# A change to a kernel

A Trainium2 kernel in Tile. Each change is traced through the code before it is run; then its result is given, and at the end why.

## The kernel

This version passes the check below. Parts that the changes do not touch are left out, as marked.

~~~python
from contextlib import ExitStack
import numpy as np
import concourse.bass as bass
import concourse.tile as tile
from concourse import mybir
from concourse.masks import make_identity
from concourse._compat import with_exitstack
F32 = mybir.dt.float32
F32R = mybir.dt.float32r
BF16 = mybir.dt.bfloat16
I32 = mybir.dt.int32
AF = mybir.ActivationFunctionType
ALU = mybir.AluOpType
AX = mybir.AxisListType
PSUM = bass.MemoryType.PSUM
DRAM = bass.MemoryType.DRAM
P = 128
T = 512
D = 256
NT = T // P
EPS = 1e-5
NEG = -1.0e30
SEG = {0: 0, 3: 512, 1: 640, 2: 1024}
CHUNKS = ((0,), (3, 1), (2,))
PW = 1280
def weave(*tasks):
    live = [[0, n, i, g] for i, (n, g) in enumerate(tasks)]
    while live:
        live.sort(key=lambda t: (t[0] / t[1], t[2]))
        try:
            next(live[0][3])
            live[0][0] += 1
        except StopIteration:
            live.pop(0)
@with_exitstack
def sandwich(ctx: ExitStack, tc: tile.TileContext, a, out, NB):
    nc = tc.nc
    const = ctx.enter_context(tc.tile_pool(name="const", bufs=1))
    dram = ctx.enter_context(tc.tile_pool(name="dram", bufs=1, space=DRAM))
    def f32(ap):
        return ap.bitcast(F32)
    ident = const.tile([P, P], F32, name="ident")
    make_identity(nc, ident)
    identb = const.tile([P, P], BF16, name="identb")
    nc.vector.tensor_copy(identb, ident)
    maskf = const.tile([P, P], F32, name="maskf")
    nc.gpsimd.memset(maskf, 0.0)
    nc.gpsimd.affine_select(maskf, maskf, pattern=[[-1, P]], compare_op=ALU.is_ge, fill=NEG,
                            base=0, channel_multiplier=1)
    maskb = const.tile([P, P], BF16, name="maskb")
    nc.vector.tensor_copy(maskb, maskf)
    mhalf = const.tile([P, NT], F32, name="mhalf")
    nc.gpsimd.memset(mhalf, -0.5)
    xmid = [dram.tile([T, D], F32, name=f"xmid{b}") for b in range(NB)]
    def rnd(dst, src):
        nc.gpsimd.tensor_scalar(dst, src, 1.0, 0.0, op0=ALU.mult, op1=ALU.add)
    def sub(dst, x, hi):
        nc.vector.tensor_tensor(dst, x, f32(hi), op=ALU.subtract)
    def tok(p):
        return p.rearrange("p (t d) -> p t d", d=D)
    def load_x(wk, src, name, bufs):
        x = wk.tile([P, NT, D], F32, tag="x", name=name, bufs=bufs)
        nc.sync.dma_start(x, src.rearrange("(t p) d -> p t d", p=P))
        return x
    def layernorm(wk, src, dst):
        st = wk.tile([P, NT, 6], F32, tag="lnst", name="lnst", bufs=3)
        mv = wk.tile([P, NT, 2], F32, tag="lnmv", name="lnmv", bufs=3)
        rs = wk.tile([P, NT], F32, tag="lnrs", name="lnrs", bufs=3)
        for t in range(NT):
            nc.vector.bn_stats(st[:, t, :], src[:, t, :])
        for t in range(NT):
            nc.vector.bn_aggr(mv[:, t, :], st[:, t, :])
        nc.gpsimd.tensor_scalar(rs, mv[:, :, 1], EPS, 0.0, op0=ALU.add, op1=ALU.add)
        nc.gpsimd.tensor_tensor(rs, rs, mhalf, op=ALU.pow)
        nm = wk.tile([P, NT], F32, tag="lnnm", name="lnnm", bufs=3)
        nc.vector.scalar_tensor_tensor(nm, mv[:, :, 0], -1.0, rs, op0=ALU.mult, op1=ALU.mult)
        for t in range(NT):
            nc.gpsimd.tensor_scalar(dst[:, t, :], src[:, t, :], rs[:, t:t + 1], nm[:, t:t + 1],
                                    op0=ALU.mult, op1=ALU.add)
    def mm3(out_, terms):
        n = len(terms)
        for i, (s, m) in enumerate(terms):
            nc.tensor.matmul(out_, s, m, start=(i == 0), stop=(i == n - 1))
    def terms_T(W, w, X):
        (Wh, Wl), (Xh, Xl) = W, X
        r = []
        for c in range(Wh.shape[1]):
            r += [(Wh[:, c, w], Xh[:, c, :]), (Wh[:, c, w], Xl[:, c, :]), (Wl[:, c, w], Xh[:, c, :])]
        return r
    def terms_tok(W, w, X, t):
        (Wh, Wl), (Xh, Xl) = W, X
        k = slice(t * P, (t + 1) * P)
        r = []
        for c in range(Wh.shape[1]):
            r += [(Xh[:, c, k], Wh[:, c, w]), (Xh[:, c, k], Wl[:, c, w]), (Xl[:, c, k], Wh[:, c, w])]
        return r
    ALLD = slice(0, D)
    def split_chunk(stage, hi, lo, src, dequant):
        n = hi.shape[-1]
        if dequant is None:
            w = stage.tile([P, 512], F32, tag="wst", name="wst", bufs=2)
            nc.sync.dma_start(w[:, :n], src)
        else:
            wi = stage.tile([P, 512], I32, tag="wsi", name="wsi", bufs=2)
            nc.sync.dma_start(wi[:, :n], src)
            w = stage.tile([P, 512], F32, tag="wst", name="wst", bufs=2)
            nc.gpsimd.tensor_scalar(w[:, :n], wi[:, :n], dequant, 0.0, op0=ALU.mult, op1=ALU.add)
        nc.scalar.activation(hi, w[:, :n], AF.Copy)
        sub(lo, w[:, :n], hi)
    def resident(pool, stage, name, shape, src, dequant=None):
        hi = pool.tile(shape, F32R, name=name + "_h", bufs=1)
        lo = pool.tile(shape, F32R, name=name + "_l", bufs=1)
        for c in range(shape[1]):
            for n0 in range(0, shape[2], 512):
                cols = slice(n0, min(n0 + 512, shape[2]))
                split_chunk(stage, hi[:, c, cols], lo[:, c, cols], src[:, c, cols], dequant)
        return hi, lo
    def causal(pt):
        for o, st_ in ((0, 640), (512, 512)):
            v = pt[:, o:o + st_ + P]
            ap = bass.AP(tensor=v.tensor, offset=v.offset, ap=[v.ap[0], [st_, 2], [1, P]])
            nc.gpsimd.affine_select(ap, ap, pattern=[[0, 2], [1, P]], compare_op=ALU.is_ge, fill=0.0,
                                    base=0, channel_multiplier=-1)
    def load_const(pool, stage, name, shape, src):
        s = stage.tile(shape, F32, tag="cst" + name, name="cst", bufs=1)
        nc.sync.dma_start(s, src)
        r = pool.tile(shape, F32R, name=name, bufs=1)
        nc.vector.tensor_copy(r, s)
        return r
    def make_helpers(wk, ps, nmm):
        def bank(tag, bufs, name):
            return ps.tile([P, 512], F32, tag=tag, name=name, bufs=bufs)
        def mmb(name):
            return bank("mm", nmm, name)
        def transposed(xn):
            for c in range(2):
                pt = mmb("ptr")
                for t in range(NT):
                    nc.tensor.transpose(pt[:, t * P:(t + 1) * P], xn[:, t, c * P:(c + 1) * P], ident)
                yield c, pt
        def split_T(xn, tag):
            h = wk.tile([P, 2, T], F32R, tag=tag + "h", name=tag + "h", bufs=1)
            l = wk.tile([P, 2, T], F32R, tag=tag + "l", name=tag + "l", bufs=1)
            for c, pt in transposed(xn):
                nc.scalar.activation(h[:, c, :], pt, AF.Copy)
                sub(l[:, c, :], pt, h[:, c, :])
            return h, l
        def recip_rows(den, H):
            pd = mmb("pden")
            for t in range(NT):
                nc.tensor.transpose(pd[:, t * H:(t + 1) * H], den[:, t * P:(t + 1) * P], ident[:H, :H])
            rc = wk.tile([P, NT, H], F32, tag="rc", name="rc", bufs=2)
            nc.vector.reciprocal(rc, pd[:, :NT * H].rearrange("p (t h) -> p t h", h=H))
            rhl = wk.tile([P, NT, 2, H], F32R, tag="rhl", name="rhl", bufs=2)
            nc.vector.tensor_copy(rhl[:, :, 0, :], rc)
            sub(rhl[:, :, 1, :], rc, rhl[:, :, 0, :])
            pr = mmb("prec")
            for t in range(NT):
                nc.tensor.transpose(pr[:2 * H, t * P:(t + 1) * P], f32(rhl[:, t]).rearrange("p i h -> p (i h)"), ident)
            R = wk.tile([2 * H, T], F32R, tag="R", name="R", bufs=1)
            nc.scalar.activation(R, pr[:2 * H, :], AF.Copy)
            return R
        return bank, mmb, transposed, split_T, recip_rows
    pre = {}
    def prepare(stage, name, src, piece):
        C, N = src.shape[1], src.shape[2]
        res = []
        for c0, c1, n0, n1 in piece:
            d = dram.tile([P, 2, c1 - c0, n1 - n0], F32, name=f"{name}_{c0}_{n0}")
            for c in range(c0, c1):
                for m in range(n0, n1, 512):
                    w = min(512, n1 - m)
                    hl = stage.tile([P, 2, 512], F32R, tag="phl", name="phl", bufs=2)
                    split_chunk(stage, hl[:, 0, :w], hl[:, 1, :w], src[:, c, m:m + w], None)
                    nc.sync.dma_start(d[:, :, c - c0, m - n0:m - n0 + w], f32(hl[:, :, :w]))
                    yield
            res.append(d)
        pre[name] = res
    wff = [dram.tile([P, 2, 768], F32, name=f"wff{f}") for f in range(6)]
    def prepare_ffn(stage):
        for k, (n, sc) in enumerate((("wg", 1.0), ("wu", 1.0), ("wd", 0.5))):
            src = a[n]
            for i in range(3):
                wi = stage.tile([P, 512], I32, tag="wsi", name="wsi", bufs=2)
# ... lines 185 to 188 left out
                w = stage.tile([P, 512], F32, tag="wst", name="wst", bufs=2)
                nc.gpsimd.tensor_scalar(w, wi, 1.0 / 127.0, sc, op0=ALU.mult, op1=ALU.mult)
                hl = stage.tile([P, 2, 512], F32R, tag="phl", name="phl", bufs=2)
# ... lines 192 to 201 left out
    def prepare_all(stage):
# ... lines 203 to 206 left out
        for n in ("wr", "wkk", "wvv"):
            yield from prepare(stage, n, a[n], [(0, 2, 0, D)])
    with ExitStack() as c1:
        wp = c1.enter_context(tc.tile_pool(name="w0", bufs=1))
        stage = c1.enter_context(tc.tile_pool(name="s0", bufs=2))
        wk = c1.enter_context(tc.tile_pool(name="k0", bufs=2))
        ps = c1.enter_context(tc.tile_pool(name="ps0", bufs=1, space=PSUM))
        bank, mmb, transposed, split_T, recip_rows = make_helpers(wk, ps, 3)
        xs = {}
        xs[0] = load_x(wk, a["x"][0], "x0", 3)
        Wq = resident(wp, stage, "wq0", [P, 2, D], a["wq0"])
        Wk = resident(wp, stage, "wk0", [P, 2, D], a["wk0"])
        bqk = wp.tile([P, 2, 2], F32, name="bqk")
        nc.sync.dma_start(bqk, a["bqk"])
        cos = wp.tile([P, 1, T], F32, name="cos")
        sin = wp.tile([P, 1, T], F32, name="sin")
# ... lines 223 to 225 left out
        def bias_rows(name):
            s = stage.tile([1, D], F32, tag="bst", name="bst", bufs=1)
            nc.sync.dma_start(s, a[name])
            h = stage.tile([1, D], F32R, tag="bsh", name="bsh", bufs=1)
            l = stage.tile([1, D], F32R, tag="bsl", name="bsl", bufs=1)
            nc.vector.tensor_copy(h, s)
            sub(l, s, h)
            r = wp.tile([2, D], F32R, name=name)
            nc.sync.dma_start(f32(r[0:1, :]), f32(h))
            nc.sync.dma_start(f32(r[1:2, :]), f32(l))
            return r
        bv, bo = bias_rows("bv"), bias_rows("bo")
        Wo = resident(wp, stage, "wo0", [P, 2, D], a["wo0"])
        sel0 = load_const(wp, stage, "sel0", [32, 2, P], a["sel0"])
        onesf = wp.tile([2, T], F32, name="onesf")
        nc.gpsimd.memset(onesf, 1.0)
        one2 = wp.tile([2, P], F32R, name="one2")
        nc.vector.tensor_copy(one2, onesf[:, :P])
        ST = [wp.tile([P, 2, 4, T], F32R, name=f"st{i}") for i in range(2)]
        for i in range(2):
# ... lines 246 to 248 left out
        V0 = [wp.tile([P, NT, 288], F32, name=f"v0_{i}") for i in range(2)]
        for i in range(2):
            nc.gpsimd.memset(V0[i], 1.0)
        X, ZS, dens, ycs = {}, {}, {}, {}
        def sP(b):
            if b not in xs:
                xs[b] = load_x(wk, a["x"][b], f"x{b}", 3)
            yield
            xn = wk.tile([P, NT, D], F32, tag="xn", name="xn", bufs=1)
            layernorm(wk, xs[b], xn)
            X[b] = split_T(xn, "xa")
            yield
        def sV(b):
            for g in range(2):
                p = mmb("pv")
                for j in range(2):
                    mm3(p[:, j * D:(j + 1) * D], terms_tok(Wv, ALLD, X[b], 2 * g + j) + [(one2, bv)])
                    yield
                nc.vector.tensor_copy(V0[b % 2][:, 2 * g:2 * g + 2, 0:272].rearrange("p t (h d) -> p t h d", d=17)[:, :, :, 0:16],
                                      p.rearrange("p (t h d) -> p t h d", t=2, d=16))
        def sA(b, u):
            z = wk.tile([P, 2, T], F32, tag="z", name="z", bufs=1)
            for i, W in enumerate((Wq, Wk)):
                p = mmb("pq")
                mm3(p, terms_T(W, slice(u * P, u * P + P), X[b]))
                nc.scalar.activation(z[:, i, :], p, AF.Identity, bias=bqk[:, i, u:u + 1])
                yield
            zr = wk.tile([P, 2, T], F32, tag="zr", name="zr", bufs=1)
            zp = z.rearrange("(i two) q t -> i two q t", two=2)
            zrp = zr.rearrange("(i two) q t -> i two q t", two=2)
            nc.sync.dma_start(zrp[:, 0], zp[:, 1])
            nc.sync.dma_start(zrp[:, 1], zp[:, 0])
            nc.vector.tensor_tensor(z, z, cos.to_broadcast([P, 2, T]), op=ALU.mult)
            nc.gpsimd.tensor_tensor(zr, zr, sin.to_broadcast([P, 2, T]), op=ALU.mult)
            nc.vector.tensor_tensor(z, z, zr, op=ALU.add)
            yield
            Z = wk.tile([P, 4, T], F32R, tag="Z", name="Z", bufs=1)
            rnd(Z[:, 1:3, :], z)
            sub(Z[:, 0:4:3, :], z, Z[:, 1:3, :])
            ZS[b, u] = Z
            yield
        def sS(b, u):
            S, Z = ST[u], ZS.pop((b, u))
# ... lines 292 to 299 left out
        def sB(b, u):
            S = ST[u]
            mx = wk.tile([P, NT, 8], F32, tag="mx", name="mx")
# ... lines 303 to 315 left out
            nm = wk.tile([P, NT, 8, 2], F32R, tag="nm", name="nm")
# ... lines 317 to 322 left out
            mr = wk.tile([16, T], F32R, tag="mr", name="mr", bufs=1)
# ... lines 324 to 328 left out
        def sC(b, u):
            S = ST[u]
            for g in range(2):
                pav = bank("av", 2, "pav")
                for jj in range(4):
                    j = 4 * g + jj
                    s, r = j // 2, 64 * (j % 2)
                    pt = wk.tile([P, PW], F32, tag="pt", name="pt", bufs=2)
                    for kbs in CHUNKS:
                        p = bank("sc", 3, "psT")
                        o = 0
                        for kb in kbs:
                            n = T - kb * P
                            nc.tensor.matmul(p[:, o:o + n], S[r:r + 50, 1, s, kb * P:(kb + 1) * P],
                                             S[r:r + 50, 0, s, kb * P:], start=True, stop=True)
                            o += n
                        o0 = SEG[kbs[0]]
                        nc.scalar.activation(pt[:, o0:o0 + o], p[:, :o], AF.Exp, scale=0.25)
                    causal(pt)
                    yield
                    for kb in range(NT):
                        n = T - kb * P
                        nc.tensor.matmul(pav[32 * jj:32 * jj + 32, kb * P:], V0[b % 2][:, kb, 17 * (8 * u + j):17 * (8 * u + j) + 32],
                                         pt[:, SEG[kb]:SEG[kb] + n], start=(kb == 0), stop=(kb == NT - 1))
                        yield
                w = 2 * u + g
                if w == 0:
                    dens[b] = wk.tile([16, T], F32, tag="den", name="den", bufs=1)
                    ycs[b] = wk.tile([P, 2, T], F32, tag="yc", name="yc", bufs=1)
                yu = wk.tile([P, T], F32, tag="yu", name="yu")
                nc.scalar.activation(yu, pav, AF.Copy)
                nc.sync.dma_start(dens[b][4 * w:4 * w + 4, :], yu.rearrange("(g r) t -> g r t", r=32)[:, 16, :])
                for jj in range(4):
                    r0 = 64 * g + 16 * jj
                    nc.sync.dma_start(ycs[b][r0:r0 + 16, u, :], yu[32 * jj:32 * jj + 16, :])
        def residual(b, y):
            layernorm(wk, y, y)
            nc.vector.tensor_tensor(xs[b], xs[b], y, op=ALU.add)
        def out_tok(y, half, W, Yhl, extra, name):
            for g in range(2):
                p = mmb(name)
                for j in range(2):
                    mm3(p[:, j * D:(j + 1) * D], terms_tok(W, ALLD, Yhl, 2 * g + j) + extra)
                    yield
                yg = y[:, 2 * g:2 * g + 2, :]
                if half == 0:
                    nc.scalar.activation(yg, tok(p), AF.Copy)
                else:
                    nc.vector.tensor_tensor(yg, yg, tok(p), op=ALU.add)
        def sD(b):
            R = recip_rows(dens[b], 16)
            yc = ycs[b]
            yh = wk.tile([P, 2, T], F32R, tag="yh", name="yh", bufs=1)
            yl = wk.tile([P, 2, T], F32R, tag="yl", name="yl", bufs=1)
            yield
            for u in range(2):
                pb = mmb("pb")
                nc.tensor.matmul(pb, sel0[:, u, :], R, start=True, stop=True)
                nc.vector.tensor_tensor(yc[:, u, :], yc[:, u, :], pb, op=ALU.mult)
            rnd(yh, yc)
            sub(yl, yc, yh)
            yield
            y = wk.tile([P, NT, D], F32, tag="yres", name="yres", bufs=1)
            yield from out_tok(y, 0, Wo, (yh, yl), [(one2, bo)], "po")
            residual(b, y)
            yield
        FX, FH = {}, {}
        def sF0(b):
            xn = wk.tile([P, NT, D], F32, tag="xn", name="xn", bufs=1)
            layernorm(wk, xs[b], xn)
            FX[b] = split_T(xn, "xf")
            yield
        def sF1(b, half):
            hh = wk.tile([P, 3, T], F32R, tag="hh", name="hh", bufs=1)
            hl = wk.tile([P, 3, T], F32R, tag="hl", name="hl", bufs=1)
            if half == 0:
                FH[b] = wk.tile([P, NT, D], F32, tag="yres", name="yres", bufs=1)
            wd = []
            for k in range(3):
                W = wk.tile([P, 2, 512], F32R, tag="wgu", name="wgu", bufs=2)
                nc.sync.dma_start(f32(W), wff[3 * half + k][:, :, 0:512])
                W2 = wk.tile([P, 2, D], F32R, tag="wd", name="wd", bufs=4)
                nc.sync.dma_start(f32(W2), wff[3 * half + k][:, :, 512:768])
                def part(o):
                    return tuple(W[:, i, o:o + 256].rearrange("p (c n) -> p c n", c=2) for i in range(2))
# ... lines 414 to 420 left out
                th = wk.tile([P, T], F32, tag="th", name="th")
# ... lines 422 to 434 left out
            if half == 1:
                residual(b, FH.pop(b))
                nc.sync.dma_start(xmid[b].rearrange("(t p) d -> p t d", p=P), xs[b])
                yield
        def chain(*gens):
            for g in gens:
                yield from g
# ... lines 442 to 447 left out
        for _ in prepare_ffn(stage):
# ... lines 449 to 470 left out
        for _ in prep:
            pass
    with ExitStack() as c2:
        wp = c2.enter_context(tc.tile_pool(name="w1", bufs=1))
        wk = c2.enter_context(tc.tile_pool(name="k1", bufs=2))
        ps = c2.enter_context(tc.tile_pool(name="ps1", bufs=1, space=PSUM))
        bank, mmb, transposed, split_T, recip_rows = make_helpers(wk, ps, 3)
        def fetch(pool, src, tag=None, name=None, bufs=1):
            t = pool.tile(list(src.shape), F32R, tag=tag or name, name=name, bufs=bufs)
            nc.sync.dma_start(f32(t), src)
            return t[:, 0], t[:, 1]
        Wq = fetch(wp, pre["wq1"][0], name="wq1")
        Wk = fetch(wp, pre["wk1"][0], name="wk1")
        mu = wp.tile([P, 2, 2], F32, name="mu")
        nc.sync.dma_start(mu, a["mu"])
        sf = wk.tile([P, T], F32, tag="yn", name="self")
        nc.sync.dma_start(sf[:8, :2 * P], a["sel1"].rearrange("k w m -> k (w m)"))
        sel1 = wp.tile([8, 2, P], F32R, name="sel1")
        nc.vector.tensor_copy(sel1.rearrange("k w m -> k (w m)"), sf[:8, :2 * P])
        V1h = [wp.tile([P, NT, 4, 66], F32R, name=f"v1h{i}") for i in range(2)]
        V1l = [wp.tile([P, NT, 4, 64], F32R, name=f"v1l{i}") for i in range(2)]
        for i in range(2):
            nc.gpsimd.memset(f32(V1h[i][:, :, :, 64:65]), 1.0)
            nc.gpsimd.memset(f32(V1h[i][:, :, :, 65:66]), 0.0)
        xs, X, QK, dens, yus, ys, Y = {}, {}, {}, {}, {}, {}, {}
        def sP(b):
            xs[b] = load_x(wk, xmid[b], f"x{b}", 2)
            yield
            xn = wk.tile([P, NT, D], F32, tag="t4", name="xn", bufs=3)
            layernorm(wk, xs[b], xn)
            X[b] = split_T(xn, "xa")
            yield
        def sV(b, q):
            W = fetch(wk, pre["wv1"][q], tag="wvs", name="wvs", bufs=1)
            vh, vl = V1h[q % 2], V1l[q % 2]
            for g in range(2):
                p = mmb("pv")
                for j in range(2):
                    mm3(p[:, j * D:(j + 1) * D], terms_tok(W, ALLD, X[b], 2 * g + j))
                    yield
                pv = p.rearrange("p (t h d) -> p t h d", t=2, d=64)
                t2 = slice(2 * g, 2 * g + 2)
                nc.scalar.activation(vh[:, t2, :, 0:64], pv, AF.Copy)
                sub(vl[:, t2], pv, vh[:, t2, :, 0:64])
        def sA(b, pr):
            w = slice(pr * P, pr * P + P)
            HL = wk.tile([P, 3, T], F32R, tag="HL", name="HL", bufs=1)
            Q = wk.tile([P, 5, T], F32R, tag="QK", name="QK")
            p = mmb("pq")
            mm3(p, terms_T(Wq, w, X[b]))
            yield
            nc.scalar.activation(HL[:, 1, :], p, AF.Copy)
            sub(HL[:, 0, :], p, HL[:, 1, :])
            p = mmb("pk")
            mm3(p, terms_T(Wk, w, X[b]))
            yield
            nc.scalar.activation(HL[:, 2, :], p, AF.Copy)
            sub(Q[:, 4, :], p, HL[:, 2, :])
            lo, hi = slice(0, 64), slice(64, 128)
            nc.sync.dma_start(f32(Q[lo, 0:2, :]), f32(HL[lo, 1:3, :]))
            nc.sync.dma_start(f32(Q[hi, 0:2, :]), f32(HL[lo, 0:3:2, :]))
            nc.sync.dma_start(f32(Q[hi, 2:4, :]), f32(HL[hi, 1:3, :]))
            nc.sync.dma_start(f32(Q[lo, 2:4, :]), f32(HL[hi, 0:3:2, :]))
            QK[b, pr] = Q
            yield
        def sC(b, pr):
            Q = QK.pop((b, pr))
            q = pr // 2
            if pr % 2 == 0:
                dens[b, q] = wk.tile([4, T], F32, tag="den", name="den", bufs=2)
            vh, vl = V1h[(pr // 2) % 2], V1l[(pr // 2) % 2]
            for i in range(2):
                hd = 2 * (pr % 2) + i
                r = slice(64 * i, 64 * i + 64)
                pt = wk.tile([P, PW], F32, tag="pt", name="pt", bufs=2)
                ph = wk.tile([P, PW], F32R, tag="ph", name="ph", bufs=2)
                pl = wk.tile([P, PW], F32R, tag="pl", name="pl", bufs=2)
                for kbs in CHUNKS:
                    p = bank("sc", 3, "psT")
                    o = 0
                    for kb in kbs:
                        n = T - kb * P
                        kk = slice(kb * P, (kb + 1) * P)
                        nc.tensor.matmul(p[:, o:o + n], Q[:, 2 * i + 1, kk], Q[:, 2 * i, kb * P:],
                                         start=True, stop=False)
                        nc.tensor.matmul(p[:, o:o + n], Q[r, 4, kk], Q[r, 2 * i, kb * P:], start=False, stop=True)
                        o += n
                    o0 = SEG[kbs[0]]
                    nc.scalar.activation(pt[:, o0:o0 + o], p[:, :o], AF.Tanh, scale=0.125 / 50.0)
                    yield
                nc.scalar.activation(pt, pt, AF.Exp, scale=50.0)
                causal(pt)
                rnd(ph, pt)
                sub(pl, pt, ph)
                pav = bank("av", 2, "pav")
                for kb in range(NT):
                    n = T - kb * P
                    sg = slice(SEG[kb], SEG[kb] + n)
                    for k, (v, m, pp) in enumerate(((vh, 66, ph), (vl, 64, ph), (vh, 66, pl))):
                        nc.tensor.matmul(pav[:m, kb * P:], v[:, kb, hd, :m], pp[:, sg],
                                         start=(kb == 0 and k == 0), stop=(kb == NT - 1 and k == 2))
                    yield
                yu = wk.tile([66, T], F32, tag="yu", name="yu", bufs=8)
                nc.scalar.activation(yu, pav[:66, :], AF.Copy)
                nc.sync.dma_start(dens[b, q][hd:hd + 1, :], yu[64:65, :])
                yus[b, pr, i] = yu
        def sN(b, q):
            if q % 2 == 0:
                Y[b, q // 2] = tuple(wk.tile([P, 4, T], F32R, tag=n, name=n, bufs=1) for n in ("yh", "yl"))
            yh, yl = Y[b, q // 2]
            R = recip_rows(dens.pop((b, q)), 4)
            yield
            for i2 in range(2):
                pr = 2 * q + i2
                w = pr % 4
                pb = mmb("pb")
                nc.tensor.matmul(pb, sel1[:, i2, :], R, start=True, stop=True)
                yn = wk.tile([P, T], F32, tag="yn", name="yn")
                for i in range(2):
                    r = slice(64 * i, 64 * i + 64)
                    nc.vector.tensor_tensor(yn[r, :], yus.pop((b, pr, i))[0:64, :], pb[r, :], op=ALU.mult)
                rnd(yh[:, w, :], yn)
                sub(yl[:, w, :], yn, yh[:, w, :])
                yield
        def sO(b, half):
            W = fetch(wk, pre["wo1"][half], tag="wos", name="wos", bufs=1)
            yh, yl = Y.pop((b, half))
            if half == 0:
                ys[b] = wk.tile([P, NT, D], F32, tag="t4", name="yres", bufs=3)
            for g in range(2):
                p = mmb("po")
                for j in range(2):
                    mm3(p[:, j * D:(j + 1) * D], terms_tok(W, ALLD, (yh, yl), 2 * g + j))
                    yield
                yg = ys[b][:, 2 * g:2 * g + 2, :]
                if half == 0:
                    nc.scalar.activation(yg, tok(p), AF.Copy)
                else:
                    nc.vector.tensor_tensor(yg, yg, tok(p), op=ALU.add)
            if half == 1:
                residual(b, ys[b])
                yield
        def residual(b, y):
            layernorm(wk, y, y)
            nc.vector.tensor_tensor(xs[b], xs[b], y, op=ALU.add)
        def sR(b):
            xn = wk.tile([P, NT, D], F32, tag="t4", name="xn", bufs=3)
            layernorm(wk, xs[b], xn)
            yield
            xf = wk.tile([P, 2, T + 1], F32, tag="xf", name="xf", bufs=1)
            nc.gpsimd.memset(xf[:, :, 0:1], 0.0)
            for c, pt in transposed(xn):
                nc.scalar.activation(xf[:, c, 1:], pt, AF.Copy)
            dx = wk.tile([P, 2, T], F32, tag="t4", name="dx", bufs=3)
            nc.gpsimd.tensor_tensor(dx, xf[:, :, 1:], xf[:, :, :T], op=ALU.subtract)
            yield
            def mixed(i):
                h = wk.tile([P, 2, T], F32R, tag="mh", name="mh", bufs=1)
                l = wk.tile([P, 2, T], F32R, tag="ml", name="ml", bufs=1)
                for c in range(2):
                    z = wk.tile([P, T], F32, tag="yn", name="xz")
                    nc.vector.scalar_tensor_tensor(z, dx[:, c, :], mu[:, i, c:c + 1], xf[:, c, :T],
                                                   op0=ALU.mult, op1=ALU.add)
                    rnd(h[:, c, :], z)
                    sub(l[:, c, :], z, h[:, c, :])
                return h, l
            W = fetch(wk, pre["wr"][0], tag="wrs", name="wrs", bufs=1)
            m = mixed(0)
            yield
            r = wk.tile([P, NT, D], F32, tag="t4", name="rr", bufs=3)
            for g in range(2):
                p = mmb("pr")
                for j in range(2):
                    mm3(p[:, j * D:(j + 1) * D], terms_tok(W, ALLD, m, 2 * g + j))
                    yield
                nc.scalar.activation(r[:, 2 * g:2 * g + 2, :], tok(p), AF.Tanh, scale=0.5)
            nc.gpsimd.tensor_scalar(r, r, 0.5, 0.5, op0=ALU.mult, op1=ALU.add)
            W = fetch(wk, pre["wkk"][0], tag="wrs", name="wrs", bufs=1)
            m = mixed(1)
            yield
            kh = wk.tile([P, 2, T], F32R, tag="t4", name="kkh", bufs=3)
            kl = wk.tile([P, 2, T], F32R, tag="t4", name="kkl", bufs=3)
            for c in range(2):
                p = mmb("pkk")
                mm3(p, terms_T(W, slice(c * P, c * P + P), m))
                k = wk.tile([P, T], F32, tag="yn", name="kr")
                nc.scalar.activation(k, p, AF.Relu)
                nc.gpsimd.tensor_tensor(k, k, k, op=ALU.mult)
                rnd(kh[:, c, :], k)
                sub(kl[:, c, :], k, kh[:, c, :])
                yield
            W = fetch(wk, pre["wvv"][0], tag="wrs", name="wrs", bufs=1)
            for g in range(2):
                p = mmb("pvv")
                for j in range(2):
                    mm3(p[:, j * D:(j + 1) * D], terms_tok(W, ALLD, (kh, kl), 2 * g + j))
                    yield
                rg = r[:, 2 * g:2 * g + 2, :]
                nc.vector.tensor_tensor(rg, rg, tok(p), op=ALU.mult)
            residual(b, r)
            nc.sync.dma_start(out[b].rearrange("(t p) d -> p t d", p=P), xs[b])
            yield
        def pieces(gen, k, total):
            n = -(-total // k)
            def part(last):
                i = 0
                for _ in gen:
                    i += 1
                    yield
                    if i == n and not last:
                        return
            return [(n, part(i == k - 1)) for i in range(k)]
        todo = {}
        def at(n, *tasks):
            for i, t in enumerate(tasks):
                todo.setdefault(n + i, []).append(t)
        def chain(*gens):
            for g in gens:
                yield from g
        for b in range(NB):
            n = 8 * b
            for pr in range(8):
                at(n + pr, (14, sC(b, pr)))
                if pr < 7:
                    at(n + pr - 1, (3, sA(b, pr)))
            at(n - 1, (4, sV(b, 0)))
            for q in range(1, 4):
                at(n + 2 * q - 2, *pieces(sV(b, q), 2, 4))
            if b == 0:
                at(n - 2, (2, sP(0)))
            nxt = [sP(b + 1)] if b + 1 < NB else []
            at(n + 6, (5, chain(sA(b, 7), *nxt)))
            for q in range(4):
                at(n + 2 * q + 2, *pieces(sN(b, q), 2, 3))
            at(n + 5, (4, sO(b, 0)))
            at(n + 9, (5, sO(b, 1)))
            at(n + 10, *pieces(sR(b), 3, 16))
        for n in sorted(todo):
            weave(*todo[n])
def layout(inp):
    f = np.float32
    def kt(w):
        o, i = w.shape
# ... lines 714 to 734 left out
    r["mu"] = np.ascontiguousarray(
        np.stack([inp["L1_ffn_mu_r"], inp["L1_ffn_mu_k"]]).reshape(2, 2, P).transpose(2, 0, 1))
    theta = (f(1.0) / np.power(f(10000.0), np.arange(0, 16, 2, dtype=f) / f(16))).astype(f)
    ang = (np.arange(1, T + 1, dtype=f)[:, None] * theta[None, :]).astype(f).astype(np.float64)
    c, s = np.cos(ang).astype(f), np.sin(ang).astype(f)
    r["cos"] = np.ascontiguousarray(np.stack([c, c], -1).reshape(T, 16).T[None].repeat(8, 0).reshape(P, T))
    r["sin"] = np.ascontiguousarray(np.stack([-s, s], -1).reshape(T, 16).T[None].repeat(8, 0).reshape(P, T))
    sel0 = np.zeros((32, 2, P), f)
    sel1 = np.zeros((8, 2, P), f)
    for m in range(P):
        for w in range(2):
            sel0[8 * w + m // 16, w, m] = sel0[16 + 8 * w + m // 16, w, m] = 1.0
        for w in range(2):
            sel1[2 * w + m // 64, w, m] = sel1[4 + 2 * w + m // 64, w, m] = 1.0
    r["sel0"], r["sel1"] = sel0, sel1
    return r
def kernel(**inputs):
    import concourse.bacc as bacc
    from concourse.bass_utils import run_bass_kernel_spmd
    inp = {k: np.asarray(v) for k, v in inputs.items()}
    NB = inp["L0_attn_x"].shape[0]
    nc = bacc.Bacc("TRN2", target_bir_lowering=False, num_devices=1)
    arrays, aps = {}, {}
    for n, v in layout(inp).items():
        v = np.ascontiguousarray(v)
        arrays[f"in_{n}"] = v
        aps[n] = nc.dram_tensor(f"in_{n}", v.shape, mybir.dt.from_np(v.dtype), kind="ExternalInput").ap()
    out = nc.dram_tensor("out_0_dram", (NB, T, D), F32, kind="ExternalOutput").ap()
# ... lines 763 to 767 left out
~~~

## The check

Each version is built for the chip and then run in the instruction-level simulator with its race detector on. The run must end, and the outputs must be finite and agree with the reference within bounds. A version can fail by a data race, a semaphore race, a deadlock, NaN or inf, wrong values, a read of memory that it has not written, or a refusal by the build. The simulator fills memory that was never written with NaN and refuses most reads of bytes that still belong to an earlier tile. Tile gives a tile its slot at its first write; tiles of one tag take their slots in the order in which the code first writes them, while other ready work may be reordered; a deadlock over slots is found when the kernel is built.

## Change 1, to the kernel above

~~~diff
--- before.py
+++ after.py
@@ -20,9 +20,7 @@
 NT = T // P
 EPS = 1e-5
 NEG = -1.0e30
-SEG = {0: 0, 3: 512, 1: 640, 2: 1024}
 CHUNKS = ((0,), (3, 1), (2,))
-PW = 1280
 def weave(*tasks):
     live = [[0, n, i, g] for i, (n, g) in enumerate(tasks)]
     while live:
@@ -115,18 +113,11 @@
                 cols = slice(n0, min(n0 + 512, shape[2]))
                 split_chunk(stage, hi[:, c, cols], lo[:, c, cols], src[:, c, cols], dequant)
         return hi, lo
-    def causal(pt):
-        for o, st_ in ((0, 640), (512, 512)):
-            v = pt[:, o:o + st_ + P]
-            ap = bass.AP(tensor=v.tensor, offset=v.offset, ap=[v.ap[0], [st_, 2], [1, P]])
-            nc.gpsimd.affine_select(ap, ap, pattern=[[0, 2], [1, P]], compare_op=ALU.is_ge, fill=0.0,
-                                    base=0, channel_multiplier=-1)
-    def load_const(pool, stage, name, shape, src):
-        s = stage.tile(shape, F32, tag="cst" + name, name="cst", bufs=1)
-        nc.sync.dma_start(s, src)
-        r = pool.tile(shape, F32R, name=name, bufs=1)
-        nc.vector.tensor_copy(r, s)
-        return r
+    def causal(pt, kbs):
+        g, n = pt.shape[1], len(kbs)
+        ap = pt[:, :, 0:n * P].rearrange("p g (k c) -> p g k c", c=P)
+        nc.gpsimd.affine_select(ap, ap, pattern=[[0, g], [0, n], [1, P]], compare_op=ALU.is_ge, fill=0.0,
+                                base=0, channel_multiplier=-1)
     def make_helpers(wk, ps, nmm):
         def bank(tag, bufs, name):
             return ps.tile([P, 512], F32, tag=tag, name=name, bufs=bufs)
@@ -145,22 +136,7 @@
                 nc.scalar.activation(h[:, c, :], pt, AF.Copy)
                 sub(l[:, c, :], pt, h[:, c, :])
             return h, l
-        def recip_rows(den, H):
-            pd = mmb("pden")
-            for t in range(NT):
-                nc.tensor.transpose(pd[:, t * H:(t + 1) * H], den[:, t * P:(t + 1) * P], ident[:H, :H])
-            rc = wk.tile([P, NT, H], F32, tag="rc", name="rc", bufs=2)
-            nc.vector.reciprocal(rc, pd[:, :NT * H].rearrange("p (t h) -> p t h", h=H))
-            rhl = wk.tile([P, NT, 2, H], F32R, tag="rhl", name="rhl", bufs=2)
-            nc.vector.tensor_copy(rhl[:, :, 0, :], rc)
-            sub(rhl[:, :, 1, :], rc, rhl[:, :, 0, :])
-            pr = mmb("prec")
-            for t in range(NT):
-                nc.tensor.transpose(pr[:2 * H, t * P:(t + 1) * P], f32(rhl[:, t]).rearrange("p i h -> p (i h)"), ident)
-            R = wk.tile([2 * H, T], F32R, tag="R", name="R", bufs=1)
-            nc.scalar.activation(R, pr[:2 * H, :], AF.Copy)
-            return R
-        return bank, mmb, transposed, split_T, recip_rows
+        return bank, mmb, transposed, split_T
     pre = {}
     def prepare(stage, name, src, piece):
         C, N = src.shape[1], src.shape[2]
@@ -211,7 +187,7 @@
         stage = c1.enter_context(tc.tile_pool(name="s0", bufs=2))
         wk = c1.enter_context(tc.tile_pool(name="k0", bufs=2))
         ps = c1.enter_context(tc.tile_pool(name="ps0", bufs=1, space=PSUM))
-        bank, mmb, transposed, split_T, recip_rows = make_helpers(wk, ps, 3)
+        bank, mmb, transposed, split_T = make_helpers(wk, ps, 3)
         xs = {}
         xs[0] = load_x(wk, a["x"][0], "x0", 3)
         Wq = resident(wp, stage, "wq0", [P, 2, D], a["wq0"])
@@ -236,7 +212,6 @@
             return r
         bv, bo = bias_rows("bv"), bias_rows("bo")
         Wo = resident(wp, stage, "wo0", [P, 2, D], a["wo0"])
-        sel0 = load_const(wp, stage, "sel0", [32, 2, P], a["sel0"])
         onesf = wp.tile([2, T], F32, name="onesf")
         nc.gpsimd.memset(onesf, 1.0)
         one2 = wp.tile([2, P], F32R, name="one2")
@@ -249,7 +224,7 @@
         V0 = [wp.tile([P, NT, 288], F32, name=f"v0_{i}") for i in range(2)]
         for i in range(2):
             nc.gpsimd.memset(V0[i], 1.0)
-        X, ZS, dens, ycs = {}, {}, {}, {}
+        X, ZS, ytok = {}, {}, {}
         def sP(b):
             if b not in xs:
                 xs[b] = load_x(wk, a["x"][b], f"x{b}", 3)
@@ -330,11 +305,12 @@
             S = ST[u]
             for g in range(2):
                 pav = bank("av", 2, "pav")
-                for jj in range(4):
-                    j = 4 * g + jj
-                    s, r = j // 2, 64 * (j % 2)
-                    pt = wk.tile([P, PW], F32, tag="pt", name="pt", bufs=2)
-                    for kbs in CHUNKS:
+                for kbs in CHUNKS:
+                    W = sum(T - kb * P for kb in kbs)
+                    pt = wk.tile([P, 4, W], F32, tag="pt", name="pt", bufs=3)
+                    for jj in range(4):
+                        j = 4 * g + jj
+                        s, r = j // 2, 64 * (j % 2)
                         p = bank("sc", 3, "psT")
                         o = 0
                         for kb in kbs:
@@ -342,25 +318,33 @@
                             nc.tensor.matmul(p[:, o:o + n], S[r:r + 50, 1, s, kb * P:(kb + 1) * P],
                                              S[r:r + 50, 0, s, kb * P:], start=True, stop=True)
                             o += n
-                        o0 = SEG[kbs[0]]
-                        nc.scalar.activation(pt[:, o0:o0 + o], p[:, :o], AF.Exp, scale=0.25)
-                    causal(pt)
-                    yield
-                    for kb in range(NT):
+                        nc.scalar.activation(pt[:, jj, :], p[:, :W], AF.Exp, scale=0.25)
+                        yield
+                    causal(pt, kbs)
+                    o = 0
+                    for kb in kbs:
                         n = T - kb * P
-                        nc.tensor.matmul(pav[32 * jj:32 * jj + 32, kb * P:], V0[b % 2][:, kb, 17 * (8 * u + j):17 * (8 * u + j) + 32],
-                                         pt[:, SEG[kb]:SEG[kb] + n], start=(kb == 0), stop=(kb == NT - 1))
+                        for jj in range(4):
+                            h = 8 * u + 4 * g + jj
+                            nc.tensor.matmul(pav[32 * jj:32 * jj + 32, kb * P:], V0[b % 2][:, kb, 17 * h:17 * h + 32],
+                                             pt[:, jj, o:o + n], start=(kb == 0), stop=(kb == 2))
+                        o += n
                         yield
                 w = 2 * u + g
-                if w == 0:
-                    dens[b] = wk.tile([16, T], F32, tag="den", name="den", bufs=1)
-                    ycs[b] = wk.tile([P, 2, T], F32, tag="yc", name="yc", bufs=1)
                 yu = wk.tile([P, T], F32, tag="yu", name="yu")
                 nc.scalar.activation(yu, pav, AF.Copy)
-                nc.sync.dma_start(dens[b][4 * w:4 * w + 4, :], yu.rearrange("(g r) t -> g r t", r=32)[:, 16, :])
-                for jj in range(4):
-                    r0 = 64 * g + 16 * jj
-                    nc.sync.dma_start(ycs[b][r0:r0 + 16, u, :], yu[32 * jj:32 * jj + 16, :])
+                py = mmb("py")
+                for t in range(NT):
+                    nc.tensor.transpose(py[:, t * P:(t + 1) * P], yu[:, t * P:(t + 1) * P], ident)
+                pv = py.rearrange("p (t h e) -> p t h e", h=4, e=32)
+                rc = wk.tile([P, NT, 4, 1], F32, tag="rc", name="rc", bufs=2)
+                nc.vector.reciprocal(rc, pv[:, :, :, 16:17])
+                if w == 0:
+                    ytok[b] = wk.tile([P, NT, D], F32, tag="ytok", name="ytok", bufs=1)
+                yv = ytok[b].rearrange("p t (w h e) -> p t w h e", h=4, e=16)[:, :, w]
+                for t in range(NT):
+                    nc.vector.tensor_tensor(yv[:, t], pv[:, t, :, 0:16], rc[:, t].to_broadcast([P, 4, 16]), op=ALU.mult)
+                yield
         def residual(b, y):
             layernorm(wk, y, y)
             nc.vector.tensor_tensor(xs[b], xs[b], y, op=ALU.add)
@@ -376,20 +360,10 @@
                 else:
                     nc.vector.tensor_tensor(yg, yg, tok(p), op=ALU.add)
         def sD(b):
-            R = recip_rows(dens[b], 16)
-            yc = ycs[b]
-            yh = wk.tile([P, 2, T], F32R, tag="yh", name="yh", bufs=1)
-            yl = wk.tile([P, 2, T], F32R, tag="yl", name="yl", bufs=1)
-            yield
-            for u in range(2):
-                pb = mmb("pb")
-                nc.tensor.matmul(pb, sel0[:, u, :], R, start=True, stop=True)
-                nc.vector.tensor_tensor(yc[:, u, :], yc[:, u, :], pb, op=ALU.mult)
-            rnd(yh, yc)
-            sub(yl, yc, yh)
+            yhl = split_T(ytok.pop(b), "xf")
             yield
             y = wk.tile([P, NT, D], F32, tag="yres", name="yres", bufs=1)
-            yield from out_tok(y, 0, Wo, (yh, yl), [(one2, bo)], "po")
+            yield from out_tok(y, 0, Wo, yhl, [(one2, bo)], "po")
             residual(b, y)
             yield
         FX, FH = {}, {}
@@ -474,7 +448,7 @@
         wp = c2.enter_context(tc.tile_pool(name="w1", bufs=1))
         wk = c2.enter_context(tc.tile_pool(name="k1", bufs=2))
         ps = c2.enter_context(tc.tile_pool(name="ps1", bufs=1, space=PSUM))
-        bank, mmb, transposed, split_T, recip_rows = make_helpers(wk, ps, 3)
+        bank, mmb, transposed, split_T = make_helpers(wk, ps, 2)
         def fetch(pool, src, tag=None, name=None, bufs=1):
             t = pool.tile(list(src.shape), F32R, tag=tag or name, name=name, bufs=bufs)
             nc.sync.dma_start(f32(t), src)
@@ -487,14 +461,12 @@
         nc.sync.dma_start(sf[:8, :2 * P], a["sel1"].rearrange("k w m -> k (w m)"))
         sel1 = wp.tile([8, 2, P], F32R, name="sel1")
         nc.vector.tensor_copy(sel1.rearrange("k w m -> k (w m)"), sf[:8, :2 * P])
-        V1h = [wp.tile([P, NT, 4, 66], F32R, name=f"v1h{i}") for i in range(2)]
-        V1l = [wp.tile([P, NT, 4, 64], F32R, name=f"v1l{i}") for i in range(2)]
-        for i in range(2):
-            nc.gpsimd.memset(f32(V1h[i][:, :, :, 64:65]), 1.0)
-            nc.gpsimd.memset(f32(V1h[i][:, :, :, 65:66]), 0.0)
+        V1 = [wp.tile([P, NT, D], F32, name=f"v1_{i}") for i in range(2)]
+        ones32 = wp.tile([P, 32], F32, name="ones32")
+        nc.gpsimd.memset(ones32, 1.0)
         xs, X, QK, dens, yus, ys, Y = {}, {}, {}, {}, {}, {}, {}
         def sP(b):
-            xs[b] = load_x(wk, xmid[b], f"x{b}", 2)
+            xs[b] = load_x(wk, xmid[b], f"x{b}", 3)
             yield
             xn = wk.tile([P, NT, D], F32, tag="t4", name="xn", bufs=3)
             layernorm(wk, xs[b], xn)
@@ -502,20 +474,16 @@
             yield
         def sV(b, q):
             W = fetch(wk, pre["wv1"][q], tag="wvs", name="wvs", bufs=1)
-            vh, vl = V1h[q % 2], V1l[q % 2]
             for g in range(2):
                 p = mmb("pv")
                 for j in range(2):
                     mm3(p[:, j * D:(j + 1) * D], terms_tok(W, ALLD, X[b], 2 * g + j))
                     yield
-                pv = p.rearrange("p (t h d) -> p t h d", t=2, d=64)
-                t2 = slice(2 * g, 2 * g + 2)
-                nc.scalar.activation(vh[:, t2, :, 0:64], pv, AF.Copy)
-                sub(vl[:, t2], pv, vh[:, t2, :, 0:64])
+                nc.scalar.activation(V1[q % 2][:, 2 * g:2 * g + 2, :], tok(p), AF.Copy)
         def sA(b, pr):
             w = slice(pr * P, pr * P + P)
             HL = wk.tile([P, 3, T], F32R, tag="HL", name="HL", bufs=1)
-            Q = wk.tile([P, 5, T], F32R, tag="QK", name="QK")
+            Q = wk.tile([P, 5, T], F32R, tag="QK", name="QK", bufs=4)
             p = mmb("pq")
             mm3(p, terms_T(Wq, w, X[b]))
             yield
@@ -533,19 +501,19 @@
             nc.sync.dma_start(f32(Q[lo, 2:4, :]), f32(HL[hi, 0:3:2, :]))
             QK[b, pr] = Q
             yield
-        def sC(b, pr):
-            Q = QK.pop((b, pr))
-            q = pr // 2
-            if pr % 2 == 0:
-                dens[b, q] = wk.tile([4, T], F32, tag="den", name="den", bufs=2)
-            vh, vl = V1h[(pr // 2) % 2], V1l[(pr // 2) % 2]
-            for i in range(2):
-                hd = 2 * (pr % 2) + i
-                r = slice(64 * i, 64 * i + 64)
-                pt = wk.tile([P, PW], F32, tag="pt", name="pt", bufs=2)
-                ph = wk.tile([P, PW], F32R, tag="ph", name="ph", bufs=2)
-                pl = wk.tile([P, PW], F32R, tag="pl", name="pl", bufs=2)
-                for kbs in CHUNKS:
+        def sC(b, q):
+            Qs = [QK.pop((b, 2 * q + i)) for i in range(2)]
+            v = V1[q % 2]
+            py = [bank("av", 3, "pav") for _ in range(2)]
+            pd = bank("av", 3, "pdn")
+            pts = []
+            for kbs in CHUNKS:
+                W = sum(T - kb * P for kb in kbs)
+                pt = wk.tile([P, 4, W], F32, tag="pt", name="pt", bufs=3)
+                pts.append(pt)
+                for hd in range(4):
+                    Q, i = Qs[hd // 2], hd % 2
+                    r = slice(64 * i, 64 * i + 64)
                     p = bank("sc", 3, "psT")
                     o = 0
                     for kb in kbs:
@@ -555,42 +523,60 @@
                                          start=True, stop=False)
                         nc.tensor.matmul(p[:, o:o + n], Q[r, 4, kk], Q[r, 2 * i, kb * P:], start=False, stop=True)
                         o += n
-                    o0 = SEG[kbs[0]]
-                    nc.scalar.activation(pt[:, o0:o0 + o], p[:, :o], AF.Tanh, scale=0.125 / 50.0)
-                    yield
-                nc.scalar.activation(pt, pt, AF.Exp, scale=50.0)
-                causal(pt)
-                rnd(ph, pt)
-                sub(pl, pt, ph)
-                pav = bank("av", 2, "pav")
-                for kb in range(NT):
+                    nc.scalar.activation(pt[:, hd, :], p[:, :W], AF.Tanh, scale=0.125 / 50.0)
+                    yield
+                    if i == 1:
+                        nc.scalar.activation(pt[:, hd - 1:hd + 1, :], pt[:, hd - 1:hd + 1, :], AF.Exp, scale=50.0)
+                causal(pt, kbs)
+                o = 0
+                for kb in kbs:
                     n = T - kb * P
-                    sg = slice(SEG[kb], SEG[kb] + n)
-                    for k, (v, m, pp) in enumerate(((vh, 66, ph), (vl, 64, ph), (vh, 66, pl))):
-                        nc.tensor.matmul(pav[:m, kb * P:], v[:, kb, hd, :m], pp[:, sg],
-                                         start=(kb == 0 and k == 0), stop=(kb == NT - 1 and k == 2))
-                    yield
-                yu = wk.tile([66, T], F32, tag="yu", name="yu", bufs=8)
-                nc.scalar.activation(yu, pav[:66, :], AF.Copy)
-                nc.sync.dma_start(dens[b, q][hd:hd + 1, :], yu[64:65, :])
-                yus[b, pr, i] = yu
+                    for hd in range(4):
+                        i = hd % 2
+                        nc.tensor.matmul(py[hd // 2][64 * i:64 * i + 64, kb * P:], v[:, kb, 64 * hd:64 * hd + 64],
+                                         pt[:, hd, o:o + n], start=(kb == 0), stop=(kb == 2))
+                    yield
+                    if kb > 0:
+                        acc = pts[0][:, :, kb * P:]
+                        nc.gpsimd.tensor_tensor(acc, acc, pt[:, :, o:o + n], op=ALU.add)
+                    o += n
+            for hd in range(4):
+                nc.tensor.matmul(pd[32 * hd:32 * hd + 32, :], ones32, pts[0][:, hd, :], start=True, stop=True)
+            yu = []
+            for i in range(2):
+                y = wk.tile([P, T], F32, tag="yu", name="yu", bufs=4)
+                nc.scalar.activation(y, py[i], AF.Copy)
+                yu.append(y)
+            dn = wk.tile([P, T], F32, tag="dn", name="dn", bufs=1)
+            nc.scalar.activation(dn, pd, AF.Copy)
+            yus[b, q] = (yu, dn)
+            yield
         def sN(b, q):
             if q % 2 == 0:
                 Y[b, q // 2] = tuple(wk.tile([P, 4, T], F32R, tag=n, name=n, bufs=1) for n in ("yh", "yl"))
             yh, yl = Y[b, q // 2]
-            R = recip_rows(dens.pop((b, q)), 4)
-            yield
-            for i2 in range(2):
-                pr = 2 * q + i2
-                w = pr % 4
+            yu, dn = yus.pop((b, q))
+            pd = mmb("pden")
+            for t in range(NT):
+                nc.tensor.transpose(pd[:, t * P:(t + 1) * P], dn[:, t * P:(t + 1) * P], ident)
+            rc = wk.tile([P, NT, 4], F32, tag="rc", name="rc", bufs=2)
+            nc.vector.reciprocal(rc, pd.rearrange("p (t h e) -> p t h e", h=4, e=32)[:, :, :, 0])
+            rhl = wk.tile([P, NT, 2, 4], F32R, tag="rhl", name="rhl", bufs=2)
+            nc.vector.tensor_copy(rhl[:, :, 0, :], rc)
+            sub(rhl[:, :, 1, :], rc, rhl[:, :, 0, :])
+            pr = mmb("prec")
+            for t in range(NT):
+                nc.tensor.transpose(pr[:8, t * P:(t + 1) * P], f32(rhl[:, t]).rearrange("p i h -> p (i h)"), ident)
+            R = wk.tile([8, T], F32R, tag="R", name="R", bufs=1)
+            nc.scalar.activation(R, pr[:8, :], AF.Copy)
+            yield
+            for i in range(2):
+                w = 2 * (q % 2) + i
                 pb = mmb("pb")
-                nc.tensor.matmul(pb, sel1[:, i2, :], R, start=True, stop=True)
-                yn = wk.tile([P, T], F32, tag="yn", name="yn")
-                for i in range(2):
-                    r = slice(64 * i, 64 * i + 64)
-                    nc.vector.tensor_tensor(yn[r, :], yus.pop((b, pr, i))[0:64, :], pb[r, :], op=ALU.mult)
-                rnd(yh[:, w, :], yn)
-                sub(yl[:, w, :], yn, yh[:, w, :])
+                nc.tensor.matmul(pb, sel1[:, i, :], R, start=True, stop=True)
+                nc.vector.tensor_tensor(yu[i], yu[i], pb, op=ALU.mult)
+                rnd(yh[:, w, :], yu[i])
+                sub(yl[:, w, :], yu[i], yh[:, w, :])
                 yield
         def sO(b, half):
             W = fetch(wk, pre["wo1"][half], tag="wos", name="wos", bufs=1)
@@ -688,23 +674,21 @@
             for g in gens:
                 yield from g
         for b in range(NB):
-            n = 8 * b
-            for pr in range(8):
-                at(n + pr, (14, sC(b, pr)))
-                if pr < 7:
-                    at(n + pr - 1, (3, sA(b, pr)))
-            at(n - 1, (4, sV(b, 0)))
-            for q in range(1, 4):
-                at(n + 2 * q - 2, *pieces(sV(b, q), 2, 4))
+            n = 4 * b
+            nxt = [sP(b + 1)] if b + 1 < NB else []
             if b == 0:
-                at(n - 2, (2, sP(0)))
-            nxt = [sP(b + 1)] if b + 1 < NB else []
-            at(n + 6, (5, chain(sA(b, 7), *nxt)))
+                at(-2, (2, sP(0)))
             for q in range(4):
-                at(n + 2 * q + 2, *pieces(sN(b, q), 2, 3))
-            at(n + 5, (4, sO(b, 0)))
-            at(n + 9, (5, sO(b, 1)))
-            at(n + 10, *pieces(sR(b), 3, 16))
+                at(n + q, (22, sC(b, q)))
+                at(n + q - 1, (6 + 2 * (q == 3), chain(sA(b, 2 * q), sA(b, 2 * q + 1), *(nxt if q == 3 else []))))
+                at(n + q - 1, (4, sV(b, q)))
+            at(n + 1, (3, chain(*([sO(b - 1, 1)] if b else []), sN(b, 0))))
+            at(n + 2, (3, sN(b, 1)))
+            at(n + 3, (7, chain(sO(b, 0), sN(b, 2))))
+            at(n + 4, (3, sN(b, 3)))
+            if b == NB - 1:
+                at(n + 5, (5, sO(b, 1)))
+            at(n + 6, *pieces(sR(b), 2, 16))
         for n in sorted(todo):
             weave(*todo[n])
 def layout(inp):
@@ -739,14 +723,11 @@
     c, s = np.cos(ang).astype(f), np.sin(ang).astype(f)
     r["cos"] = np.ascontiguousarray(np.stack([c, c], -1).reshape(T, 16).T[None].repeat(8, 0).reshape(P, T))
     r["sin"] = np.ascontiguousarray(np.stack([-s, s], -1).reshape(T, 16).T[None].repeat(8, 0).reshape(P, T))
-    sel0 = np.zeros((32, 2, P), f)
     sel1 = np.zeros((8, 2, P), f)
     for m in range(P):
         for w in range(2):
-            sel0[8 * w + m // 16, w, m] = sel0[16 + 8 * w + m // 16, w, m] = 1.0
-        for w in range(2):
             sel1[2 * w + m // 64, w, m] = sel1[4 + 2 * w + m // 64, w, m] = 1.0
-    r["sel0"], r["sel1"] = sel0, sel1
+    r["sel1"] = sel1
     return r
 def kernel(**inputs):
     import concourse.bacc as bacc
~~~

### Trace

1. Diff in order.
- Constants: `SEG` and `PW` go.
- `causal(pt, kbs)` masks a `[P, 4, W]` tile.
- `recip_rows`, `load_const`, `sel0` go; `make_helpers` returns four names.
- Layer-0 `sC`: chunk loop outside, heads inside, `pt` `[P,4,W]` bufs 3, `pav` quadrants, transposes into `py`, new `ytok`.
- `sD`: `split_T(ytok.pop(b), "xf")`.
- Phase 2: `make_helpers(wk, ps, 2)`, tag `av` 3, `V1`, `ones32`, `x` bufs 3, `QK` bufs 4.
- Layer-1 `sC(b, q)`: four heads, gpsimd sums, `pd`, `dn`.
- `sN`: inlined reciprocal rows.
- Schedule: 4 steps per batch; `sR` in two pieces at n+6.
- `layout`: `sel0` goes.

2. `causal`. For `(3, 1)`, n = 2, the view covers columns 0:256: kb 3 at 0:128 and kb 1's first 128 columns at 128:256, both diagonal blocks. For `(0,)` and `(2,)` it covers 0:128, also the diagonal. Pattern `[[0, g], [0, n], [1, P]]` matches `[P, 4, n, 128]`. The mask is right.

3. Layer-0 `pav`. Does interleaving four heads break accumulation? Order of kb is 0, 3, 1, 2; `start=(kb == 0)` and `stop=(kb == 2)` hit first and last. Each head writes its own 32 partitions, and the Trainium skill's PSUM page clears written bits per bank and 32-partition quadrant. Four separate quadrants stay independent, and kb 0 covers all 512 columns. `V0` columns end at 17*15+32 = 287, within 288 set by the memset.

4. `py` and `ytok`. After transposition, token t, head jj, column 16 is the denominator; `pv[:, :, :, 16:17]` reads it. `yv` takes w in 0..3, feature 64w + 16h + e, which is 16*(8u+4g+jj)+e. `split_T` then yields the transposed form. One PSUM input plus an SBUF input per multiply is legal. `sD` shares tags `xfh`/`xfl` with `sF0`; the layer-0 schedule (442 to 470, partly left out) decides the interleaving, so nothing is concluded there.

5. PSUM count in phase 2: mm 2 + av 3 + sc 3 = 8 banks. It fits. SBUF growth: `QK` +20 KiB, `x` +4, `dn` +2, against `pt/ph/pl` -6, `yu` -8, `V1` about -8, `den` -4: about level.

6. Layer-1 `sC`. `py[hd // 2]` uses partitions 64i:64i+64, two quadrants each, again with separate clears. `acc` for kb 3 is columns 384:, width 128; kb 1 is 128:, width 384; kb 2 is 256:, width 256. Each matches `pt[:, :, o:o + n]`. The kb 0 matmuls read `pts[0]` earlier in code, so Tile orders the overwrite after them. `ones32` fills 32 rows per head; `sN` takes column 0 of each. Values agree.

7. `X` has one buffer. At n+2, does `sP(b+1)` overwrite before `sV(b,3)` reads? The chain's eighth call (key 7/8) does `split_T`; the last `sV` matmul is in its fourth call (key 3/4). Reads come first in code.

8. `x` bufs 3: `sP(b+2)` at n+6 finds b and b+1 live, so three tiles. `sP(b+3)` at n+10 follows `sR(b)`, ended at n+7. It fits. `QK` 4: two for q, two for q+1.

9. Tag `t4`, bufs 3, under the new schedule. Previously `sR(b)` ran at n+10..n+12 and the next `sO(.,0)` at n+13. Now `sR(b)` runs at n+6, n+7, and `sO(b+1,0)` is at (n+4)+3 = n+7. Do they overlap in live tiles? Take b = 0 and 1, step 7.
 Yields of `sR`: layernorm 1, `dx` 2, `mixed(0)` 3, four `pr` 7, `mixed(1)` 8. The first piece ends there. So the second piece opens with `kh` and `kl`, while `rr` is live until `residual(b, r)`. That is `rr`, `kkh`, `kkl`: three slots, all held. `kh` and `kl` are read until the last `pvv` matmul.
 `sO(1,0)` writes `ys[1]`, tag `t4`, at `nc.scalar.activation(yg, tok(p), AF.Copy)`: a fourth tile, which must wait for `kkh`, `kkl` or `rr`.

10. Can `sR(0)` finish without `sO(1,0)`? The weave for step 7 has `sR` weight 8 and the `sO` chain weight 7. `mm` first writes in key order:
- 0: `pkk` c=0, then `po` g=0.
- 1/8: `pkk` c=1.
- 2/8: `pvv` g=0.
- 2/7: `sO` call 3 issues the `ys` write for g=0 and begins `po` g=1.
- 4/8: `sR` call 5 evacuates `pvv` g=0 and begins `pvv` g=1.
 `mm` has two slots. `po` g=0 keeps one, because its evacuation writes `ys`. `pkk` c=1 and `pvv` g=0 pass through the other. `po` g=1 is first written before `pvv` g=1, so it takes the freed slot and also needs `ys` to be evacuated.
 Now `pvv` g=1 needs an `mm` slot, both held by `po`; `po` needs `ys`; `ys` needs `kkh`, `kkl` or `rr`; those are released only after `pvv` g=1 (t = 2, 3 read `kh`, `kl`; `rr` is multiplied by it). The cycle is closed.

11. Does any freedom break it? Reordering of ready work does not change first-write order within a tag. Were `ys` to take a slot before `kl`, `kl` would wait for `ys`, held until `sO(1,1)` in a later step, whose `mm` tiles come after `pvv`. `sA(2,0)` and `sV(2,0)`, if NB exceeds 2, only add more `mm` tiles; `po` g=0 and g=1 still precede `pvv` g=1. The cycle needs NB of at least 2. NB is the input's batch size, not printed, but the code with `nxt` and `sO(b - 1, 1)` is written for several batches.

12. Rest, briefly: `yu` bufs 4 holds two pairs across `sC(q)` and `sN(q-1)`; `V1` parity separates q and q+1; `sel1` row order 4i+h matches `rhl`.

13. Weighing: arithmetic, accumulation flags and bank totals hold. The slot cycle of step 10 between `t4` and the two-bank `mm` tag does not depend on timing, and it would be met while the kernel is built, before any simulated value. The forecast is a deadlock.

Verdict before the run: it deadlocks (chance of passing: 5 in 100).

### Result

The version deadlocked.

~~~text
DeadlockException: Deadlock detected!
Tile x3_12099 (needed by I-12100, InstDMACopy from kernel.py::61) is waiting for a slot of tag 'x' of pool 'k1' (bufs=3); all of that tag's slots are held by x0_9175, x1_9874, x2_10941.
Tile xf_13055 (needed by I-13056, InstMemset from kernel.py::607) is waiting for a slot of tag 'xf' (without tag= or offset=, a tile's tag is its name) of pool 'k1' (bufs=1); all of that tag's slots are held by xf_11897.
Tile wvs_11373 (needed by I-11374, InstDMACopy from kernel.py::454) is waiting for a slot of tag 'wvs' (without tag= or offset=, a tile's tag is its name) of pool 'k1' (bufs=1); all of that tag's slots are held by wvs_11047.
Tile yres_11024 (needed by I-11136, InstActivation from kernel.py::593) is waiting for a slot of tag 't4' of pool 'k1' (bufs=3); all of that tag's slots are held by kkh_11000, kkl_11001, rr_10829.
Tile wrs_11939 (needed by I-11940, InstDMACopy from kernel.py::454) is waiting for a slot of tag 'wrs' (without tag= or offset=, a tile's tag is its name) of pool 'k1' (bufs=1); all of that tag's slots are held by wrs_11115.
Tile pvv_11199 (needed by I-11200, InstMatmult from kernel.py::81) is waiting for a slot of tag 'mm' of pool 'ps1' (bufs=2); all of that tag's slots are held by po_11025, po_11137.
Tile wos_12180 (needed by I-12181, InstDMACopy from kernel.py::454) is waiting for a slot of tag 'wos' (without tag= or offset=, a tile's tag is its name) of pool 'k1' (bufs=1); all of that tag's slots are held by wos_11570.
Tile dn_11297 (needed by I-11298, InstActivation from kernel.py::551) is waiting for a slot of tag 'dn' (without tag= or offset=, a tile's tag is its name) of pool 'k1' (bufs=1); all of that tag's slots are held by dn_10933.
If the tiles on a line above must be live at the same time, raise bufs= for their tag or give some of them another tag.
  line 744, in kernel: with tile.TileContext(nc, schedule_with_timeline_sim=True) as tc:
~~~

## Trying a fix

Steps 9 and 10 found it: `yres_11024` waits in `t4` for `kkh_11000`, `kkl_11001`, `rr_10829`, while `pvv_11199` waits in `mm` for `po_11025`, `po_11137`. `at(n + 6, *pieces(sR(b), 2, 16))` set it off; the repair must finish `sR(b)` before step n+7.

~~~diff
--- before.py
+++ after.py
@@ -689,5 +689,5 @@
             if b == NB - 1:
                 at(n + 5, (5, sO(b, 1)))
-            at(n + 6, *pieces(sR(b), 2, 16))
+            at(n + 6, *pieces(sR(b), 1, 16))
         for n in sorted(todo):
             weave(*todo[n])
~~~

All of `sR(b)` now falls in step n+6, after `sO(b, 1)` at n+5 and before `sO(b + 1, 0)` at n+7. There `sP(b + 2)` writes its `xn` at key 7/8, after the last `pvv` matmuls, so `kkh` or `kkl` frees a slot. No tile is added. The two `mm` banks serve `sR`, `sA`, `sP`, `sV` and `sN` together, but their evacuations need nothing later. Values never yet simulated remain the risk. Chance of passing: 82 in 100.

The patched version passed the check.

The run confirms that `sR(b)` kept whole in step n+6 removes the cycle, and the values, never simulated before, pass; the patched version was not run on a chip. The patch cures the fault. It gives up the overlap of `sR(b)`'s second half with step n+7. "the repair must finish `sR(b)` before step n+7" is false: a slot for `ys` outside `t4` would also break the cycle, where SBUF has room.

## Why change 1 failed

The deciding rule is the one stated in the check: first writes of one tag keep the order of the code, whatever else is reordered. A cycle that runs through two tags is therefore fixed when the kernel is built.

Before the change, `sR(b)` ran at n+10 to n+12 and `sO(b+1, 0)` at n+13, so sharing `t4` was harmless, and `mm` had three slots.

On a chip. The build stops while the instructions are being ordered, so no program exists and nothing reaches a chip.

The trace in hindsight. Steps 9 and 10 decided it, and they hold.

Step 11 left NB open at "at least 2"; the printed `x3_12099` shows at least four batches. Step 4 left the layer-0 order to omitted lines, and the verdict did not rest on it. The trace named no second fault, and the patched version showed none.

To carry over. When a schedule change makes two tasks share a weave step, list per tag the tiles each holds while waiting for the other's tag, and follow first-write order across both tags, particularly where the same change cuts a tag's slots, as `mm` went from 3 to 2.
